# A change to a kernel

A Trainium2 kernel in Tile for eight cores. Each change is traced through the code before it is run; then its result is given, and at the end why.

## The inputs

From the reference program:

~~~python
kernel_name = 'mk_conv_attn_hybrid_d2_conv_nchw128_043e4c'
def setup_float32(seed: int = 0):
    np.random.seed(seed)
    _w = jnp.asarray
    def _rec_inputs():
        import jax
        import jax.numpy as jnp
        _gk = jax.random.key(0)
        x = -0.0005207 + 1.001 * jax.random.normal(jax.random.fold_in(_gk, 1), (4, 128, 64, 64), jnp.float32)
        return x
    x = _rec_inputs()
    def _L0_conv_setup():
        import jax, jax.numpy as jnp
        import numpy as np
        B, C, H, W = (4, 128, 64, 64)
        CQ = C // 2
        key = jax.random.key(0)
        ks = jax.random.split(key, 7)
        std = float(np.sqrt(2.0 / C))
        return {'x': jax.random.normal(ks[0], (B, C, H, W), dtype=jnp.float32), 'Wq': jax.random.normal(ks[1], (CQ, C), dtype=jnp.float32) * std, 'bq': jnp.zeros((CQ,), dtype=jnp.float32), 'Wk': jax.random.normal(ks[2], (CQ, C), dtype=jnp.float32) * std, 'bk': jnp.zeros((CQ,), dtype=jnp.float32), 'Wv': jax.random.normal(ks[3], (C, C), dtype=jnp.float32) * std, 'bv': jnp.zeros((C,), dtype=jnp.float32)}
    _L0_conv_all = _L0_conv_setup()
    _L0_conv_in = {k: v for k, v in _L0_conv_all.items() if k in ('Wq', 'bq', 'Wk', 'bk', 'Wv', 'bv', )}
    del _L0_conv_all
    def _L1_attn_setup():
        import jax, jax.numpy as jnp
        import numpy as np
        B, T, C = (4, 4096, 128)
        key = jax.random.key(0)
        k1, k2, k3, k4 = jax.random.split(key, 4)
        x = jax.random.normal(k1, (B, T, C), dtype=jnp.float32)
        s = 1.0 / np.sqrt(C)
        Wq = jax.random.normal(k2, (C, C), dtype=jnp.float32) * s
        Wk = jax.random.normal(k3, (C, C), dtype=jnp.float32) * s
        Wv = jax.random.normal(k4, (C, C), dtype=jnp.float32) * s
        return {'x': x, 'Wq': Wq, 'Wk': Wk, 'Wv': Wv}
    _L1_attn_all = _L1_attn_setup()
    _L1_attn_in = {k: v for k, v in _L1_attn_all.items() if k in ('Wq', 'Wk', 'Wv', )}
    del _L1_attn_all
    def _L1_ffn_setup():
        import jax, jax.numpy as jnp
        import numpy as np
        BN_EPS = 1e-05
        key = jax.random.key(0)
        k1, k2, k3 = jax.random.split(key, 3)
        B, T, I, H = (64, 2048, 128, 128)
        x = jax.random.normal(k1, (B, T, I), dtype=jnp.float32)
        W = jax.random.normal(k2, (H, I), dtype=jnp.float32) * (1.0 / np.sqrt(I))
        V = jnp.linalg.qr(jax.random.normal(k3, (H, H), dtype=jnp.float32))[0]
        gamma = jnp.ones((H,), dtype=jnp.float32)
        beta = jnp.zeros((H,), dtype=jnp.float32)
        return {'x': x, 'W': W, 'V': V, 'gamma': gamma, 'beta': beta}
    _L1_ffn_all = _L1_ffn_setup()
    _L1_ffn_in = {k: v for k, v in _L1_ffn_all.items() if k in ('W', 'V', 'gamma', 'beta', )}
    del _L1_ffn_all
    return {
        "x": x,
        "L0_conv_Wq": _L0_conv_in["Wq"],
        "L0_conv_bq": _L0_conv_in["bq"],
        "L0_conv_Wk": _L0_conv_in["Wk"],
        "L0_conv_bk": _L0_conv_in["bk"],
        "L0_conv_Wv": _L0_conv_in["Wv"],
        "L0_conv_bv": _L0_conv_in["bv"],
        "L1_attn_Wq": _L1_attn_in["Wq"],
        "L1_attn_Wk": _L1_attn_in["Wk"],
        "L1_attn_Wv": _L1_attn_in["Wv"],
        "L1_ffn_W": _L1_ffn_in["W"],
        "L1_ffn_V": _L1_ffn_in["V"],
        "L1_ffn_gamma": _L1_ffn_in["gamma"],
        "L1_ffn_beta": _L1_ffn_in["beta"],
    }
def setup_inputs():
    return {k: jnp.asarray(v).astype(jnp.bfloat16) for k, v in setup_float32(0).items()}
~~~

## The kernel

This version passes the check below. Parts that the changes do not touch are left out, as marked.

~~~python
from contextlib import ExitStack
import ml_dtypes
import numpy as np
from concourse import bass, mybir
from concourse.libnrt import PhysicalAddress, get_dma_mask_from_physical, logical_to_physical_core_id
BF = mybir.dt.bfloat16
F32 = mybir.dt.float32
ALU = mybir.AluOpType
ACTF = mybir.ActivationFunctionType
AX = mybir.AxisListType
POOL = mybir.EngineType.Pool
GROUPS = [list(range(8))]
NEG = -30000.0
LOK, HIK = 1e-29, 1e30
VBOUND = 1.1
BOUNDC = 32.0
SHIFT = 36.0
CFACT = 1.9
NDVE = 6
PE, ACT, DVE = mybir.EngineType.PE, mybir.EngineType.Activation, mybir.EngineType.DVE
SCALE1 = float(1.0 / np.sqrt(128.0))
def input_shard_spec():
    return {}
def _route(arm, rank):
    logical = arm.logical - arm.logical % 8 + rank
    phys = logical_to_physical_core_id(logical, arm.node_id_4, trn_type="TRN2")
    pa = PhysicalAddress.from_phys(phys)
    return pa, get_dma_mask_from_physical(int(arm) % 128, phys)
def kernel(tc, ins, outs):
    nc = tc.nc
    out = outs[0]
    V, S, T, G = nc.vector, nc.scalar, nc.tensor, nc.gpsimd
# ... lines 33 to 38 left out
    cb_d = nc.inline_tensor(np.concatenate([eye, tri01, np.ones((128, 128))], 1).astype(bf), "cb")
    grp = np.kron(np.eye(32), np.full((4, 4), 0.25))
    sel = np.zeros((128, 4))
    sel[0:32] = np.kron(np.ones((8, 1)), np.eye(4)) / 8.0
    cf_d = nc.inline_tensor(np.concatenate([grp, eye, sel], 1).astype(np.float32), "cf")
    ca_d = nc.inline_tensor(np.concatenate([grp * (NDVE / 8.0), np.full((128, 128), -CFACT / 128.0)], 1).astype(np.float32), "ca")
    pc = np.zeros((2, 128, 2), np.float32)
    pc[1, :, 0] = 1.0
    pc[0, :, 1] = -1e20
    pc_d = nc.inline_tensor(pc, "pc")
    with ExitStack() as es:
        cst = es.enter_context(tc.sbuf_pool(name="cst", bufs=1))
        wk_stack = es.enter_context(ExitStack())
        wk = wk_stack.enter_context(tc.sbuf_pool(name="wk", bufs=4))
        ps_stack = es.enter_context(ExitStack())
        psS = ps_stack.enter_context(tc.psum_pool(name="psS", bufs=2))
        psO = ps_stack.enter_context(tc.psum_pool(name="psO", bufs=1))
        psM = ps_stack.enter_context(tc.psum_pool(name="psM", bufs=2))
        warm = cst.tile([128, 2], F32, name="warm")
        V.memset(warm[:], 0.0)
        S.activation(warm[:, 1:2], warm[:, 0:1], ACTF.Exp)
        xq = [cst.tile([128, 1024], BF, name=f"xq{i}") for i in range(4)]
        xs = [xq[i // 2][:, (i % 2) * 512:(i % 2) * 512 + 512] for i in range(8)]
# ... lines 62 to 66 left out
        cb = cst.tile([128, 384], BF, name="cb_s")
        cf = cst.tile([128, 260], F32, name="cf_s")
        ca = cst.tile([128, 256], F32, name="ca_s")
        pcs = cst.tile([128, 2], F32, name="pc_s")
        wqk = cst.tile([128, 128], BF, name="wqk")
# ... lines 72 to 77 left out
        grpd, negm = ca[:, 0:128], ca[:, 128:256]
        identb, tris, ones_b = cb[:, 0:128], cb[:, 128:256], cb[:, 256:384]
        grps, identf, sels = cf[:, 0:128], cf[:, 128:256], cf[0:32, 256:260]
        wnat = {}
        for i, n in enumerate(["L0_conv_Wv", "L1_attn_Wq", "L1_attn_Wk", "L1_attn_Wv", "L1_ffn_W", "L1_ffn_V"]):
            wnat[n] = cst.tile([128, 128], BF, name="n_" + n)
        G.dma_start(out=wnat["L0_conv_Wv"][:], in_=ins["L0_conv_Wv"][:, :])
        vecs = cst.tile([128, 4], BF, name="vecs")
# ... lines 86 to 88 left out
        bvrow = cst.tile([1, 128], BF, name="bvrow")
# ... lines 90 to 94 left out
        wsz = [384] * 5 + [128]
        q0 = [cst.tile([128, wsz[w]], BF, name=f"q0_{w}") for w in range(6)]
        ksub = cst.tile([64, 256], BF, name="ksub")
        qsub = cst.tile([64, 128], BF, name="qsub")
        negc = cst.tile([128, 2], F32, name="negc")
        k0 = [cst.tile([128, 256], BF, name=f"k0_{i}") for i in range(8)]
        v0 = [cst.tile([128, 4, 132], BF, name=f"v0_{i}") for i in range(8)]
        xT = [cst.tile([128, 4, 128], F32, name=f"xT{w}") for w in range(4)]
        t1 = [cst.tile([128, 4, 128], F32, name=f"t1_{w}") for w in range(4)]
        xl = [[cst.tile([128, 1024], BF, name=f"xl{o}_{w}") for w in range(4)] for o in range(2)]
        vm = [cst.tile([128, 512], BF, name=f"vm{w}") for w in range(4)]
        qp = [cst.tile([128, 512], BF, name=f"qp{w}") for w in range(4)]
        x2 = [cst.tile([128, 2, 264], BF, name=f"x2_{w}") for w in range(4)]
        t2T = [cst.tile([128, 512], F32, name=f"t2T{w}") for w in range(4)]
        tails = cst.tile([128, 64], BF, name="tails")
        rtail = cst.tile([128, 72], BF, name="rtail")
        lsum = cst.tile([128, 33], F32, name="lsum")
        wst = cst.tile([128, 8, 6], F32, name="wst")
        stS = cst.tile([4, 128], F32, name="stS")
        stR = cst.tile([32, 128], F32, name="stR")
        res = [cst.tile([128, 512], BF, name=f"res{w}") for w in range(4)]
        allo = [cst.tile([128, 8, 512], BF, name=f"allo{w}") for w in range(4)]
        mhalf = cst.tile([128, 4], F32, name="mhalf")
        onef = cst.tile([1, 128], F32, name="onef")
        gbb = cst.tile([128, 128], F32, name="gbb")
        vbb = cst.tile([128, 128], F32, name="vbb")
        amat = cst.tile([128, 128], BF, name="amat")
        wv1 = cst.tile([128, 129], BF, name="wv1")
        wfs = cst.tile([128, 128], F32, name="wfs")
        wfT = cst.tile([128, 128], BF, name="wfT")
        vT4 = cst.tile([128, 128], BF, name="vT4")
        vrow = cst.tile([128, 1], F32, name="vrow")
        g5 = cst.tile([128, 2], F32, name="g5")
        st4 = cst.tile([128, 4], F32, name="st4")
        wkT = cst.tile([128, 192], BF, name="wkT")
# ... lines 130 to 139 left out
        def rstd(out_ap, var_ap, n):
            t = wk.tile([128, n], F32, name="vpe", tag=f"vpe{n}")
            tv = t[:].unsqueeze(2) if len(var_ap.shape) == 3 else t[:]
            mh = mhalf[:, 0:n].unsqueeze(2) if len(var_ap.shape) == 3 else mhalf[:, 0:n]
            V.tensor_scalar(tv, var_ap, 1e-5, None, ALU.add)
            G.tensor_tensor(out_ap, tv, mh, ALU.pow)
        def pe_T(src_ap, dt=BF, ident=None, shape=(128, 128)):
            t = psM.tile([shape[1], shape[0]], dt, name="mT", tag="m")
            T.transpose(t[:], src_ap, identb if ident is None else ident)
            return t
        head = ExitStack()
        head.enter_context(tc.manual_schedule(engines={PE, ACT, DVE}))
        gst = cst.tile([128, NDVE, 6], F32, name="gst")
        sa = cst.tile([128, 2, 8 - NDVE], F32, name="sa")
        junk = cst.tile([128, 512], BF, name="junk")
# ... lines 155 to 160 left out
        wqTf = cst.tile([128, 128], F32, name="wqTf")
        wkTf = cst.tile([128, 64], F32, name="wkTf")
        wvTf = cst.tile([128, 128], F32, name="wvTf")
# ... lines 164 to 167 left out
        def heat(n):
            for _ in range(n):
                t = psO.tile([128, 512], F32, name="heat", tag="O1")
                T.matmul(t[:, 0:384], lhsT=identb, rhs=cb[:], start=True, stop=True)
        heat(4)
        gmv = cst.tile([128, 4], F32, name="gmv")
        V.tensor_reduce(gmv[:, 2:4], sa[:], AX.X, ALU.add)
        V.bn_aggr(gmv[:, 0:2], gst[:])
        V.scalar_tensor_tensor(gmv[:, 1:2], gmv[:, 0:1], gmv[:, 0:1], gmv[:, 1:2], ALU.mult, ALU.add)
        V.scalar_tensor_tensor(gmv[:, 0:2], gmv[:, 2:4], 1.0 / (512 * NDVE), gmv[:, 0:2], ALU.mult, ALU.add)
        vecf = cst.tile([128, 4], F32, name="vecf")
        G.tensor_copy(vecf[:], vecs[:])
        pg = psM.tile([128, 2], F32, name="pg", tag="m")
        T.matmul(pg[:], lhsT=grpd, rhs=gmv[:, 0:2], start=True, stop=True)
        heat(4)
        gna = cst.tile([128, 4], F32, name="gna")
        gg = cst.tile([128, 2], F32, name="gg")
# ... lines 185 to 189 left out
        wqT = cst.tile([128, 128], BF, name="wqT")
        wvT = cst.tile([128, 128], BF, name="wvT")
# ... lines 192 to 196 left out
        qb = cst.tile([128, 1], F32, name="qb")
        def q_proj(w, eng=None):
            p = psM.tile([128, 512], F32, name="pq", tag="m")
            n = wsz[w] // 128
            t = 3 * w
            while t < 3 * w + n:
                e = min(3 * w + n, (t // 4 + 1) * 4)
                T.matmul(p[:, (t - 3 * w) * 128:(e - 3 * w) * 128], lhsT=wqT[:], rhs=xs[t // 4][:, (t % 4) * 128:(t % 4) * 128 + (e - t) * 128],
                         start=t == 3 * w, stop=e == 3 * w + n)
                t = e
            if eng is S:
                S.activation(q0[w][:], p[:, 0:wsz[w]], ACTF.Identity, bias=qb[:])
            else:
                V.tensor_scalar(q0[w][:], p[:, 0:wsz[w]], qb[:], None, ALU.add)
        def k_proj(i, eng=None):
            p = psM.tile([128, 256], F32, name="pk", tag="m")
            xi = xs[i].rearrange("c (a r t) -> c a r t", r=2, t=128)
            for r in range(2):
                T.matmul(p[:].rearrange("c (a t) -> c a t", t=128), lhsT=wkT[:, 64 * r:64 * r + 128], rhs=xi[:, :, r, :], start=r == 0, stop=r == 1)
            if eng is S:
                S.copy(k0[i][:], p[:])
            else:
                V.tensor_copy(k0[i][:], p[:])
        def v_proj(i):
            p = psM.tile([128, 4, 128], F32, name="pv", tag="m")
            for j in range(4):
                T.matmul(p[:, j, :], lhsT=xs[i][:, j * 128:(j + 1) * 128], rhs=wvT[:], start=(j == 0), stop=(j == 3))
            V.tensor_copy(v0[i][:, :, 0:128], p[:])
        def x_T(w):
            p = psM.tile([128, 4, 128], F32, name="pxT", tag="m")
            for j in range(4):
                T.matmul(p[:, j, :], lhsT=xs[w][:, j * 128:(j + 1) * 128], rhs=identb, start=(j == 0), stop=(j == 3))
            V.tensor_tensor(xT[w][:], p[:], vbb[:, None, :].to_broadcast([128, 4, 128]), ALU.add)
        p = psS.tile([128, 2, 512], F32, name="pks", tag="S")
# ... lines 231 to 240 left out
        p = psO.tile([128, 512], F32, name="pmx", tag="O0")
        T.matmul(p[:, 0:256], lhsT=qsub[:], rhs=ksub[:], start=True, stop=True)
        V.tensor_reduce(negc[:, 0:1], p[:, 0:256], AX.X, ALU.max)
        p = psO.tile([128, 512], F32, name="pnc", tag="O1")
        T.matmul(p[:, 0:1], lhsT=negm, rhs=negc[:, 0:1], start=True, stop=True)
        V.tensor_copy(negc[:, 1:2], p[:, 0:1])
        v_proj(0)
        k_proj(1)
        v_proj(1)
        head.close()
        def prep_bias():
            G.tensor_scalar(gbb[:], gbb[:], gb, None, ALU.mult)
            bvf = cst.tile([1, 128], F32, name="bvf")
            G.tensor_copy(bvf[:], bvrow[:])
            pvb = psM.tile([128, 128], F32, name="pvb", tag="m")
            T.matmul(pvb[:], lhsT=gbb[:], rhs=wvTf[:], start=True, stop=False)
            T.matmul(pvb[:], lhsT=onef[:], rhs=bvf[:], start=False, stop=True)
            V.tensor_copy(vbb[:], pvb[:])
        def prep_attn():
            sh = {}
            for n in ["L1_attn_Wq", "L1_attn_Wk", "L1_attn_Wv"]:
                f = wk.tile([128, 1], F32, name="c0", tag="c0")
                V.tensor_copy(f[:], wnat[n][:, 0:1])
                sh[n] = cst.tile([128, 128], BF, name="sh_" + n)
                V.tensor_scalar(sh[n][:], wnat[n][:], f[:], None, ALU.subtract)
            pA = psM.tile([128, 128], F32, name="pA", tag="m")
            T.matmul(pA[:], lhsT=sh["L1_attn_Wq"][:], rhs=sh["L1_attn_Wk"][:], start=True, stop=True)
            V.tensor_scalar(amat[:], pA[:], SCALE1, None, ALU.mult)
            t = pe_T(sh["L1_attn_Wv"][:])
            V.tensor_copy(wv1[:, 0:128], t[:])
        def prep_ffn():
            f = wk.tile([128, 1], F32, name="c0", tag="c0")
            V.tensor_copy(f[:], wnat["L1_ffn_W"][:, 0:1])
            V.tensor_scalar(wfs[:], wnat["L1_ffn_W"][:], f[:], None, ALU.subtract)
            wfb = cst.tile([128, 128], BF, name="wfb")
# ... lines 276 to 280 left out
            vT = cst.tile([128, 128], BF, name="vT")
            V.tensor_copy(vT[:], t[:])
            V.tensor_reduce(vrow[:], wnat["L1_ffn_V"][:], AX.X, ALU.add)
            pG = psM.tile([128, 128], F32, name="pG", tag="m")
# ... lines 285 to 295 left out
        def l0_qk(w, g):
            s = psS.tile([128, 2, 512], F32, name="S", tag="S")
            p = wk.tile([128, 2, 512], BF, name="P", tag="P", bufs=5)
            m, n = (1, 384) if w < 5 else (4, 128)
            for a in range(m):
                for r in range(2):
                    kt = 2 * (m * g + a) + r
                    T.matmul(s[:, r, a * n:(a + 1) * n], lhsT=k0[kt // 4][64 * r:64 * r + 64, (kt % 4) // 2 * 128:(kt % 4) // 2 * 128 + 128],
                             rhs=q0[w][64 * r:64 * r + 64, :], start=a == 0, stop=a == m - 1)
            S.activation(p[:, :, 0:m * n], s[:, :, 0:m * n], ACTF.Exp, bias=negc[:, 1:2])
            return p
        def l0_pv(w, g, p, o):
            m, n = (1, 3) if w < 5 else (4, 1)
            for a in range(m):
                for r in range(2):
                    kt = 2 * (m * g + a) + r
                    for j in range(n):
                        for h in range(2):
                            T.matmul(o[h][:, j * 129:(j + 1) * 129], lhsT=p[64 * h:64 * h + 64, r, (a * n + j) * 128:(a * n + j + 1) * 128],
                                     rhs=v0[kt // 4][64 * h:64 * h + 64, kt % 4, 0:129], start=(kt == 0 and j == 0), stop=(kt == 31 and j == n - 1))
        def l0_epi_a(lw, o):
            n = wsz[lw] // 128
            sb = wk.tile([128, 3, 129], F32, name="osb", tag="osb", bufs=2)
            sbf = sb[:].rearrange("c j f -> c (j f)")[:, 0:n * 129]
            with tc.high_priority():
                V.tensor_copy(sbf, o[0][:, 0:n * 129])
                V.tensor_tensor(sbf, sbf, o[1][:, 0:n * 129], ALU.add)
            V.tensor_copy(lsum[:, 3 * lw:3 * lw + n].unsqueeze(2), sb[:, 0:n, 128:129])
            rl = wk.tile([128, 3], F32, name="rl", tag="rl")
            V.reciprocal(rl[:, 0:n], lsum[:, 3 * lw:3 * lw + n])
            mv = wk.tile([128, 3, 2], F32, name="lmv", tag="lmv")
            for j in range(n):
                b = 3 * lw + j
                tt = t1[b // 4][:, b % 4, :]
                V.scalar_tensor_tensor(tt, sb[:, j, 0:128], rl[:, j:j + 1], xT[b // 4][:, b % 4, :], ALU.mult, ALU.add)
                st = wk.tile([128, 6], F32, name="lst", tag="lst")
                V.bn_stats(st[:], tt)
                V.bn_aggr(mv[:, j, :], st[:])
            rs = wk.tile([128, 3], F32, name="lrs", tag="lrs")
            rstd(rs[:, 0:n].unsqueeze(2), mv[:, 0:n, 1:2], n)
            for j in range(n):
                b = 3 * lw + j
                me = xl[0][b // 4]
                V.tensor_scalar(me[:, (b % 4) * 128:(b % 4 + 1) * 128], t1[b // 4][:, b % 4, :], mv[:, j, 0:1], rs[:, j:j + 1], ALU.subtract, ALU.mult)
                G.memset(me[:, (b % 4) * 128:(b % 4) * 128 + 1], 1.0)
        def l0_epi_b(w):
            me = xl[0][w]
            t = psM.tile([128, 512], BF, name="mT4", tag="m")
            for j in range(4):
                T.transpose(t[:, j * 128:(j + 1) * 128], me[:, j * 128:(j + 1) * 128], identb)
            V.tensor_copy(me[:, 512:1024], t[:])
            for arm in tc.SwitchCoreId([POOL], n=128):
                pa, mask = _route(arm, arm.logical % 8 ^ 1)
                cc.remote_dma(xl[1][w][:], me[:], remote_sem=sem_x[w], pid=pa.pnc, routing_id=pa.rid, dma_engine_mask=mask)
        def l1_vm(w):
            cc.wait_inc(sem_x[w], 16, acquire=[xl[1][w][:]])
            V.tensor_scalar(vm[w][:], xl[1][w][:, 0:512], pcs[:, 0:1], None, ALU.mult)
        def l1_q(w):
            p = psM.tile([128, 512], F32, name="pq1", tag="m")
            T.matmul(p[:], lhsT=amat[:], rhs=xl[0][w][:, 512:1024], start=True, stop=True)
            V.tensor_copy(qp[w][:], p[:])
            sq = wk.tile([128, 512], BF, name="sq", tag="sq")
            V.tensor_tensor(sq[:], qp[w][:], qp[w][:], ALU.mult)
            return sq
        def l1_qb(w, sq):
            p = psM.tile([128, 512], F32, name="pn", tag="m")
            T.matmul(p[:], lhsT=ones_b, rhs=sq[:], start=True, stop=True)
            V.tensor_scalar(qp[w][0:1, :], p[0:1, :], -64.0 / BOUNDC, SHIFT - 0.5 * BOUNDC, ALU.mult, ALU.add)
        def l1_units(b):
            u = [[(0, 2 * b, 0, "tri"), (1, 2 * b, 0, "par"), (1, 2 * b + 1, 0, "par"), (0, 2 * b + 1, 128, "tri")]]
            for i in range(b):
                u.append([(0, 2 * i, 0, None), (1, 2 * i, 0, None), (0, 2 * i + 1, 0, None), (1, 2 * i + 1, 0, None)])
            return u
        def l1_qk(b, unit):
            w, c = b // 2, (b % 2) * 256
            s = psS.tile([128, 1024], F32, name="S1", tag="S")
            p = wk.tile([128, 1536], BF, name="P1", tag="P1")
# ... lines 373 to 381 left out
            return p
        def l1_pv(unit, p, u, first, last):
            for h, (who, kt, c0, mask) in enumerate(unit):
                src = vm[kt // 4] if mask == "par" else xl[who][kt // 4]
                vx = src[:, (kt % 4) * 128:(kt % 4 + 1) * 128]
                T.matmul(u[:, c0:256], lhsT=vx, rhs=p[:, h * 256:h * 256 + 256 - c0], start=first and h == 0, stop=last and h == 3)
        def l1_epi_a(b, u):
            w, c = b // 2, 2 * (b % 2)
            us = wk.tile([128, 256], BF, name="us", tag="us")
            V.tensor_copy(us[:], u[:])
            return us
        def l1_epi_b(b, us):
            w, c = b // 2, 2 * (b % 2)
            x2n = wk.tile([128, 2, 128], BF, name="x2n", tag="x2n")
            t2 = wk.tile([128, 2, 128], F32, name="t2", tag="t2")
            t2b = wk.tile([128, 2, 128], BF, name="t2b", tag="t2b")
            rl = wk.tile([128, 2], F32, name="rl", tag="rl")
            mv = wk.tile([128, 2, 2], F32, name="lmv2", tag="lmv2")
            o = psM.tile([128, 2, 256], F32, name="po1", tag="m")
# ... lines 401 to 405 left out
            for j in range(2):
                V.scalar_tensor_tensor(t2[:, j, :], o[:, j, 0:128], rl[:, j:j + 1], t1[w][:, c + j, :], ALU.mult, ALU.add)
                st = wk.tile([128, 6], F32, name="lst", tag="lst")
                V.bn_stats(st[:], t2[:, j, :])
                V.bn_aggr(mv[:, j, :], st[:])
            rs = wk.tile([128, 2], F32, name="lrs2", tag="lrs2")
# ... lines 412 to 417 left out
        def l1_epi_c(b, x2n, t2b):
            w, hb = b // 2, b % 2
            t = psM.tile([128, 256], BF, name="mT2", tag="m")
            for j in range(2):
                T.transpose(t[:, j * 128:(j + 1) * 128], x2n[:, j, :], identb)
            V.tensor_copy(x2[w][:, hb, 8:264], t[:])
            G.tensor_copy(tails[:, 8 * b:8 * b + 8], x2[w][:, hb, 256:264])
            p = psM.tile([128, 256], F32, name="pwx", tag="m")
            T.matmul(p[:], lhsT=wfT[:], rhs=x2[w][:, hb, 8:264], start=True, stop=True)
            V.bn_stats(wst[:, b, :], p[:])
        def l1_epi_d(b, t2b):
            w, hb = b // 2, b % 2
            t = psM.tile([128, 256], BF, name="mT2", tag="m")
            for j in range(2):
                T.transpose(t[:, j * 128:(j + 1) * 128], t2b[:, j, :], identb)
            V.tensor_scalar(t2T[w][:, hb * 256:hb * 256 + 256], t[:], 0.5, None, ALU.add)
        prog = [(0, w, g) for w in range(6) for g in range(16 if w < 5 else 4)]
# ... lines 435 to 437 left out
        def do_qk(item):
            layer, w, g = item
            return l0_qk(w, g) if layer == 0 else l1_qk(w, g[0])
        later = {}
        def defer(i, fn):
            later.setdefault(i, []).append(fn)
        for i in range(2, 8):
            defer(2 * (i - 2), lambda i=i: k_proj(i))
            defer(2 * (i - 2) + 1, lambda i=i: v_proj(i))
        defer(12, prep_bias)
        defer(13, lambda: x_T(0))
        for w in range(1, 4):
            defer(16 + 3 * w, lambda w=w: x_T(w))
        for w in range(1, 6):
            defer(16 * w - 8, lambda w=w: q_proj(w))
        defer(38, prep_attn)
        defer(54, prep_ffn)
        for w, at in enumerate([32, 48, 64, 84]):
            at2 = at + (9 if w < 3 else 7)
            defer(at + (6 if w < 3 else 4), lambda w=w: l0_epi_b(w))
            box = {}
            defer(at2, lambda w=w, box=box: box.update(sq=l1_q(w)))
            defer(at2 + 2, lambda w=w, box=box: l1_qb(w, box["sq"]))
            defer(at + 12, lambda w=w: l1_vm(w))
        region = es.enter_context(ExitStack())
        acc = None
# ... lines 464 to 466 left out
        for i, item in enumerate(prog):
# ... lines 468 to 471 left out
            if layer == 0:
                last = g == (15 if w < 5 else 3)
                if g == 0:
                    acc = [psO.tile([128, 512], F32, name=f"O{b}", tag=f"O{b}") for b in range(2)]
# ... lines 476 to 478 left out
            else:
                unit, first, last = g
                if first:
                    nu += 1
                    acc = psO.tile([128, 256], F32, name="U", tag=f"O{nu % 2}")
# ... lines 484 to 492 left out
        for i in sorted(k for k in later if k < n + 9):
            for fn in later.pop(i):
                fn()
        region.close()
        ok = cst.tile([128, 33], F32, name="ok")
        ok2 = cst.tile([128, 33], F32, name="ok2")
        wmv = cst.tile([128, 2], F32, name="wmv")
# ... lines 500 to 519 left out
        t = psM.tile([128, 4], F32, name="mst2", tag="m")
        T.matmul(t[:], lhsT=stR[:], rhs=sels, start=True, stop=True)
        bn = cst.tile([128, 8], F32, name="bn")
        V.tensor_copy(bn[:, 0:4], t[:])
# ... lines 524 to 527 left out
        wff = cst.tile([128, 128], BF, name="wff")
        V.tensor_scalar(wff[:, 1:128], wfs[:, 1:128], bn[:, 6:7], None, ALU.mult)
        V.scalar_tensor_tensor(wff[:, 0:1], bn[:, 0:1], bn[:, 6:7], g5[:, 1:2], ALU.mult, ALU.subtract)
        t = pe_T(wff[:])
        wT2 = cst.tile([128, 128], BF, name="wT2")
# ... lines 533 to 535 left out
        lzb = cst.tile([128, 1], BF, name="lzb")
        V.tensor_copy(lzb[:], pcs[:, 1:2])
        cnt_f = cst.tile([128, 1], F32, name="cnt_f")
        V.tensor_scalar(cnt_f[:], bn[:, 2:3], 32.9, None, ALU.is_lt)
        onec = cst.tile([128, 1], F32, name="onec")
        V.memset(onec[:], 1.0)
        t = psM.tile([1, 1], F32, name="pbad", tag="m")
        T.matmul(t[:], lhsT=cnt_f[:], rhs=onec[:], start=True, stop=True)
        bad_i = cst.tile([1, 1], mybir.dt.int32, name="bad_i")
        V.tensor_copy(bad_i[:], t[:])
        ps_stack.close()
        ov = out.rearrange("b c h w -> c b (h w)").rearrange("c b (s q t) -> c b s q t", q=2, t=256)
        def gather(w):
            av = allo[w][:].rearrange("c (b q) (s t) -> c b q s t", q=2, t=256)
            for arm in tc.SwitchCoreId([POOL, mybir.EngineType.SP], n=128):
                r = arm.logical % 8
                if r:
                    pa, mask = _route(arm, 0)
                    cc.remote_dma(allo[w][:, r, :], res[w][:], remote_sem=sem_o[w], pid=pa.pnc, routing_id=pa.rid, dma_engine_mask=mask)
                else:
                    cnt = sum(bin(_route_from(arm, i)).count("1") for i in range(1, 8))
                    nc.sync.dma_start(out=ov[:, 0, 2 * w:2 * w + 2, 0, :], in_=res[w][:].rearrange("c (s t) -> c s t", t=256))
                    cc.wait_inc(sem_o[w], cnt, acquire=[allo[w][:]])
                    for s in range(2):
                        nc.sync.dma_start(out=ov[:, 1:4, 2 * w + s, 0, :], in_=av[:, 1:4, 0, s])
                        nc.sync.dma_start(out=ov[:, :, 2 * w + s, 1, :], in_=av[:, :, 1, s])
        psz_stack = es.enter_context(ExitStack())
        psZ = psz_stack.enter_context(tc.psum_pool(name="psZ", bufs=2, reuse_waits="tile"))
        u = [None] * 4
        z = [[None, None] for _ in range(4)]
        def w_part(w, tau):
            zt = psZ.tile([128, 512], F32, name=f"z{w}", tag=f"z{w}")
            z[w][tau % 2] = zt
            T.matmul(zt[:, 0:128].rearrange("c (s l) -> c s l", s=2), lhsT=wT2[:],
                     rhs=x2[w][:, :, 8 + tau:8 + tau + 253:4], start=True, stop=tau == -8)
            if w == 0 and tau in (-5, -1):
                lane = 1 if tau == -5 else 0
                T.matmul(zt[:, lane:lane + 1], lhsT=ones_b, rhs=lzb[:], start=False, stop=False)
        order = es.enter_context(ExitStack())
        order.enter_context(tc.manual_schedule(engines={PE, ACT}))
        for half in range(2):
            ws = (2 * half, 2 * half + 1)
            for w in ws:
                w_part(w, -8)
            for tau in range(-8, 4):
                for w in ws:
# ... lines 582 to 584 left out
                    un = wk.tile([128, 128], BF, name="u", tag=f"u{w}")
# ... lines 586 to 599 left out
def _route_from(arm, rank):
    phys = logical_to_physical_core_id(arm.logical - arm.logical % 8 + rank, arm.node_id_4, trn_type="TRN2")
    return get_dma_mask_from_physical(phys, int(arm) % 128)
def _exact(tc, ins, out, wnat, vecf, bvrow, grps, identb, identf, mhalf, bufs):
    nc = tc.nc
    V, S, T, G = nc.vector, nc.scalar, nc.tensor, nc.gpsimd
    X, Q, K, VT = bufs
    iota_d = nc.inline_tensor(np.tile(np.arange(512, dtype=np.float32), (128, 1)), "fb_iota")
    thr_d = nc.inline_tensor((np.arange(128)[:, None] - 512.0 * np.arange(8)[None, :]).astype(np.float32), "fb_thr")
    t1_d = nc.dram_tensor("fb_t1", [128, 4096], F32)
    xh_d = nc.dram_tensor("fb_xh", [128, 4096], BF)
    x2_d = nc.dram_tensor("fb_x2", [128, 4 * 4096], BF)
    t2_d = nc.dram_tensor("fb_t2", [128, 4 * 4096], F32)
    ws_d = nc.dram_tensor("fb_ws", [128, 4 * 48], F32)
    xin = ins["x"].rearrange("b c h w -> b c (h w)")
    with tc.sbuf_pool(name="fbc", bufs=1) as c, tc.sbuf_pool(name="fbw", bufs=1) as w, tc.psum_pool(name="fbp", bufs=1) as pp:
        Ss = c.tile([128, 4096], F32, name="fS")
        P = c.tile([128, 4096], BF, name="fP")
        iota = c.tile([128, 512], F32, name="fiota")
        thr = c.tile([128, 8], F32, name="fthr")
        nc.sync.dma_start(out=iota[:], in_=iota_d[:, :])
        wT = {}
        for i, n in enumerate(["L0_conv_Wq", "L0_conv_Wk", "L0_conv_Wv", "L1_attn_Wq", "L1_attn_Wk", "L1_attn_Wv"]):
            r = 64 if i < 2 else 128
            src = c.tile([r, 128], BF, name=f"fw{i}")
            nc.sync.dma_start(out=src[:], in_=ins[n][:, :])
            p = pp.tile([128, r], BF, name="fpt", tag="t")
            T.transpose(p[:], src[:], identb[0:r, 0:r])
            wT[n] = c.tile([128, r], F32, name=f"fwT{i}")
            V.tensor_copy(wT[n][:], p[:])
        p = pp.tile([128, 128], BF, name="fpt", tag="t")
        T.transpose(p[:], wnat["L1_ffn_W"][:], identb)
        wfF = c.tile([128, 128], BF, name="fwfF")
        V.tensor_copy(wfF[:], p[:])
        bk = c.tile([64, 1], BF, name="fbk")
        nc.sync.dma_start(out=bk[:], in_=ins["L0_conv_bk"][:].rearrange("(p o) -> p o", o=1))
        onef = c.tile([1, 128], F32, name="fone")
        V.memset(onef[:], 1.0)
        bvf = c.tile([1, 128], F32, name="fbv")
        V.tensor_copy(bvf[:], bvrow[:])
        bqk = c.tile([64, 2], F32, name="fbqk")
        V.tensor_copy(bqk[:, 0:1], vecf[0:64, 0:1])
        V.tensor_copy(bqk[:, 1:2], bk[:])
        wb = [c.tile([128, 128], BF, name=f"fwb{i}") for i in range(3)]
        ab = c.tile([128, 2], F32, name="fab")
        bias = c.tile([128, 2], F32, name="fbias")
        vrow = c.tile([128, 128], F32, name="fvrow")
        def rsq(dst, var, eps):
            t = w.tile([128, 1], F32, name="fv", tag="fv")
            V.tensor_scalar(t[:], var, eps, None, ALU.add)
            G.tensor_tensor(dst, t[:], mhalf[:, 0:1], ALU.pow)
        def project(n, r, dst, i, b):
            p = pp.tile([128, 512], F32, name="fpp", tag="p", bufs=2)
            T.matmul(p[0:r, :], lhsT=wb[i][:, 0:r], rhs=X[:, n * 512:(n + 1) * 512], start=True, stop=True)
            V.tensor_scalar(dst[0:r, n * 512:(n + 1) * 512], p[0:r, :], b, None, ALU.add)
        def values(j):
            p = pp.tile([128, 512], F32, name="fpp", tag="p", bufs=2)
            T.matmul(p[:, 0:128], lhsT=X[:, j * 128:(j + 1) * 128], rhs=wb[2][:], start=True, stop=True)
            V.tensor_tensor(VT[:, j * 128:(j + 1) * 128], p[:, 0:128], vrow[:], ALU.add)
        def attend(iq, r, scale, causal):
            qt = w.tile([128, 128], BF, name="fq", tag="fq")
            V.tensor_copy(qt[0:r, :], Q[0:r, bass.ds(iq, 128)])
            for n in range(8):
                p = pp.tile([128, 512], F32, name="fpp", tag="p", bufs=2)
                T.matmul(p[:], lhsT=qt[0:r, :], rhs=K[0:r, n * 512:(n + 1) * 512], start=True, stop=True)
                if causal:
                    pen = w.tile([128, 512], F32, name="fpen", tag="fpen")
# ... lines 667 to 672 left out
            m = w.tile([128, 2], F32, name="fm", tag="fm")
# ... lines 674 to 676 left out
            l = w.tile([128, 1], F32, name="fl", tag="fl")
            V.tensor_reduce(l[:], P[:], AX.X, ALU.add)
            V.reciprocal(l[:], l[:])
            o = pp.tile([128, 128], F32, name="fo", tag="o")
            for j in range(32):
                p = pp.tile([128, 128], BF, name="fpt", tag="t")
                T.transpose(p[:], P[:, j * 128:(j + 1) * 128], identb)
                pt = w.tile([128, 128], BF, name="fPT", tag="fPT", bufs=2)
# ... lines 685 to 687 left out
        def norm(t, dst):
            st = w.tile([128, 6], F32, name="fst", tag="fst")
            mv = w.tile([128, 3], F32, name="fmv", tag="fmv")
            V.bn_stats(st[:], t)
            V.bn_aggr(mv[:, 0:2], st[:])
            rsq(mv[:, 2:3], mv[:, 1:2], 1e-5)
            V.tensor_scalar(dst, t, mv[:, 0:1], mv[:, 2:3], ALU.subtract, ALU.mult)
        def turn(src, dt, ident):
            p = pp.tile([128, 128], dt, name="ftu", tag="u")
            T.transpose(p[:], src, ident)
            d = w.tile([128, 128], dt, name="ftd", tag="ftd" + str(dt))
            V.tensor_copy(d[:], p[:])
            return d
        with tc.For_i(0, 4, 1) as ib:
            nc.sync.dma_start(out=X[:].rearrange("c (o t) -> c o t", o=1), in_=xin[bass.ds(ib, 1), :, :].rearrange("o c t -> c o t"))
            st = w.tile([128, 8, 6], F32, name="fgst", tag="fgst")
            for n in range(8):
                V.bn_stats(st[:, n, :], X[:, n * 512:(n + 1) * 512])
            mv = w.tile([128, 4], F32, name="fgmv", tag="fgmv")
            V.bn_aggr(mv[:, 0:2], st[:])
            V.scalar_tensor_tensor(mv[:, 1:2], mv[:, 0:1], mv[:, 0:1], mv[:, 1:2], ALU.mult, ALU.add)
            p = pp.tile([128, 512], F32, name="fpp", tag="p", bufs=2)
# ... lines 710 to 715 left out
            for i, n in enumerate(["L0_conv_Wq", "L0_conv_Wk", "L0_conv_Wv"]):
                r = 64 if i < 2 else 128
                V.tensor_scalar(wb[i][:, 0:r], wT[n][:], ab[:, 0:1], None, ALU.mult)
                if i < 2:
                    p = pp.tile([128, 512], F32, name="fpp", tag="p", bufs=2)
                    T.matmul(p[0:64, 0:1], lhsT=wT[n][:], rhs=ab[:, 1:2], start=True, stop=True)
                    V.tensor_tensor(bias[0:64, i:i + 1], p[0:64, 0:1], bqk[:, i:i + 1], ALU.add)
            gbb = w.tile([128, 128], F32, name="fgbb", tag="fgbb")
            V.memset(gbb[:], 1.0)
            V.tensor_scalar(gbb[:], gbb[:], ab[:, 1:2], None, ALU.mult)
            p = pp.tile([128, 512], F32, name="fpp", tag="p", bufs=2)
# ... lines 727 to 734 left out
            with tc.For_i(0, 4096, 128) as iq:
                o, l = attend(iq, 64, 1.0, False)
                xc = w.tile([128, 128], BF, name="fxc", tag="fxc")
                V.tensor_copy(xc[:], X[:, bass.ds(iq, 128)])
                xt = turn(xc[:], BF, identb)
                t1 = w.tile([128, 128], F32, name="ft1", tag="ft1")
                V.scalar_tensor_tensor(t1[:], o[:], l[:], xt[:], ALU.mult, ALU.add)
                nc.sync.dma_start(out=t1_d[:, bass.ds(iq, 128)], in_=t1[:])
                xn = w.tile([128, 128], BF, name="fxn", tag="fxn")
# ... lines 744 to 757 left out
            with tc.For_i(0, 4096, 128) as iq:
                o, l = attend(iq, 128, SCALE1, True)
                t1 = w.tile([128, 128], F32, name="ft1", tag="ft1")
                nc.sync.dma_start(out=t1[:], in_=t1_d[:, bass.ds(iq, 128)])
                t2 = w.tile([128, 128], F32, name="ft2", tag="ft2")
                V.scalar_tensor_tensor(t2[:], o[:], l[:], t1[:], ALU.mult, ALU.add)
                xn = w.tile([128, 128], BF, name="fxn", tag="fxn")
# ... lines 765 to 771 left out
            st = w.tile([128, 8, 6], F32, name="fgst", tag="fgst")
            for n in range(8):
                p = pp.tile([128, 512], F32, name="fpp", tag="p", bufs=2)
# ... lines 775 to 777 left out
        sta = w.tile([128, 32, 6], F32, name="fsta", tag="fsta")
        nc.sync.dma_start(out=sta[:].rearrange("c n s -> c (n s)"), in_=ws_d[:, :])
        mv = w.tile([128, 4], F32, name="fbmv", tag="fbmv")
# ... lines 781 to 784 left out
        vF = c.tile([128, 128], F32, name="fvF")
        vT = c.tile([128, 128], F32, name="fvT")
        V.tensor_copy(vF[:], wnat["L1_ffn_V"][:])
        p = pp.tile([128, 128], F32, name="ftu", tag="u")
        T.transpose(p[:], vF[:], identf)
        V.tensor_copy(vT[:], p[:])
        y = c.tile([128, 4], F32, name="fy")
# ... lines 792 to 795 left out
        with tc.For_i(0, 4096, 64) as it:
            xc = w.tile([128, 4, 64], BF, name="fsx", tag="fsx")
            tt = w.tile([128, 4, 64], F32, name="fs2", tag="fs2")
            nc.sync.dma_start(out=xc[:], in_=x2v[:, :, bass.ds(it, 64)])
            nc.sync.dma_start(out=tt[:], in_=t2v[:, :, bass.ds(it, 64)])
            p = pp.tile([128, 512], F32, name="fpp", tag="p", bufs=2)
            T.matmul(p[:, 0:256], lhsT=wfF[:], rhs=xc[:].rearrange("c b t -> c (b t)"), start=True, stop=True)
            z = w.tile([128, 4, 64], F32, name="fz", tag="fz")
            V.tensor_scalar(z[:].rearrange("c b t -> c (b t)"), p[:, 0:256], mv[:, 2:3], mv[:, 3:4], ALU.mult, ALU.subtract)
            r = w.tile([128, 4, 64], BF, name="fr", tag="fr")
            for k in range(64):
                ps = pp.tile([128, 4], F32, name="fps", tag="s")
                T.matmul(ps[:], lhsT=vT[:], rhs=y[:], start=True, stop=True)
                a = w.tile([128, 4], F32, name="fa", tag="fa", bufs=2)
# ... lines 810 to 815 left out
~~~

## The check

Each version is built for the chip and then run in the instruction-level simulator with its race detector on. The run must end, and the outputs must be finite and agree with the reference within bounds. A version can fail by a data race, a semaphore race, a deadlock, NaN or inf, wrong values, a read of memory that it has not written, or a refusal by the build. The simulator fills memory that was never written with NaN and refuses most reads of bytes that still belong to an earlier tile. Tile gives a tile its slot at its first write; tiles of one tag take their slots in the order in which the code first writes them, while other ready work may be reordered; a deadlock over slots is found when the kernel is built. The race detector takes semaphore waits and drains, with what follows from them, as order. Queue order serves between TensorE's matmuls and transposes, except in the row-tile case below; on another engine it does not order a compute instruction's write after an earlier compute instruction's read, whatever the distance. It also counts as data races, when nothing orders them, two engines on one PSUM bank and 32-partition quadrant, reads included; two matmuls from different row tiles of one tiling mode into one bank and quadrant; and two Pool instructions in which different Q7 cores both read or both write the same 16 partitions, the cores being counted from each operand's start partition. A wait on an engine's compute instruction covers its earlier compute instructions. Most reads of SBUF or PSUM bytes last written under another tensor's name are refused, padding included.

## Change 1, to the kernel above

~~~diff
--- before.py
+++ after.py
@@ -41,7 +41,7 @@
     sel = np.zeros((128, 4))
     sel[0:32] = np.kron(np.ones((8, 1)), np.eye(4)) / 8.0
     cf_d = nc.inline_tensor(np.concatenate([grp, eye, sel], 1).astype(np.float32), "cf")
-    ca_d = nc.inline_tensor(np.concatenate([grp * (NDVE / 8.0), np.full((128, 128), -CFACT / 128.0)], 1).astype(np.float32), "ca")
+    ca_d = nc.inline_tensor((grp * (NDVE / 8.0)).astype(np.float32), "ca")
     pc = np.zeros((2, 128, 2), np.float32)
     pc[1, :, 0] = 1.0
     pc[0, :, 1] = -1e20
@@ -66,7 +66,7 @@
             eng.dma_start(out=xq[i][:].rearrange("c (s t) -> c s t", t=256), in_=src.rearrange("o c s q t -> c (o s q) t"))
         cb = cst.tile([128, 384], BF, name="cb_s")
         cf = cst.tile([128, 260], F32, name="cf_s")
-        ca = cst.tile([128, 256], F32, name="ca_s")
+        ca = cst.tile([128, 128], F32, name="ca_s")
         pcs = cst.tile([128, 2], F32, name="pc_s")
         wqk = cst.tile([128, 128], BF, name="wqk")
         nc.scalar.dma_start(out=wqk[0:64, :], in_=ins["L0_conv_Wq"][:, :])
@@ -75,7 +75,7 @@
         nc.sync.dma_start(out=ca[:], in_=ca_d[:, :])
         nc.sync.dma_start(out=cf[:], in_=cf_d[:, :])
         nc.sync.dma_start(out=pcs[:], in_=pc_d[bass.ds(par_sp, 1), :, :].rearrange("o p f -> p (o f)"))
-        grpd, negm = ca[:, 0:128], ca[:, 128:256]
+        grpd = ca[:]
         identb, tris, ones_b = cb[:, 0:128], cb[:, 128:256], cb[:, 256:384]
         grps, identf, sels = cf[:, 0:128], cf[:, 128:256], cf[0:32, 256:260]
         wnat = {}
@@ -92,11 +92,11 @@
         G.dma_start(out=vecs[:, 2:3], in_=ins["L1_ffn_beta"][:].rearrange("(p o) -> p o", o=1))
         for n in ["L1_attn_Wq", "L1_attn_Wk", "L1_attn_Wv", "L1_ffn_W", "L1_ffn_V"]:
             nc.sync.dma_start(out=wnat[n][:], in_=ins[n][:, :])
-        wsz = [384] * 5 + [128]
-        q0 = [cst.tile([128, wsz[w]], BF, name=f"q0_{w}") for w in range(6)]
+        q0 = [cst.tile([128, 256], BF, name=f"q0_{w}") for w in range(8)]
         ksub = cst.tile([64, 256], BF, name="ksub")
         qsub = cst.tile([64, 128], BF, name="qsub")
-        negc = cst.tile([128, 2], F32, name="negc")
+        negc = cst.tile([128, 1], F32, name="negc")
+        mxb = cst.tile([128, 1], BF, name="mxb")
         k0 = [cst.tile([128, 256], BF, name=f"k0_{i}") for i in range(8)]
         v0 = [cst.tile([128, 4, 132], BF, name=f"v0_{i}") for i in range(8)]
         xT = [cst.tile([128, 4, 128], F32, name=f"xT{w}") for w in range(4)]
@@ -165,11 +165,11 @@
         S.copy(wkTf[:], tq[:, 64:128])
         tv = pe_T(wnat["L0_conv_Wv"][:])
         S.copy(wvTf[:], tv[:])
-        def heat(n):
+        def heat(t, n):
             for _ in range(n):
-                t = psO.tile([128, 512], F32, name="heat", tag="O1")
-                T.matmul(t[:, 0:384], lhsT=identb, rhs=cb[:], start=True, stop=True)
-        heat(4)
+                T.matmul(t, lhsT=identb, rhs=cb[:], start=True, stop=True)
+        ht = psO.tile([128, 512], F32, name="heat", tag="O1")
+        heat(ht[:, 0:384], 6)
         gmv = cst.tile([128, 4], F32, name="gmv")
         V.tensor_reduce(gmv[:, 2:4], sa[:], AX.X, ALU.add)
         V.bn_aggr(gmv[:, 0:2], gst[:])
@@ -179,7 +179,7 @@
         G.tensor_copy(vecf[:], vecs[:])
         pg = psM.tile([128, 2], F32, name="pg", tag="m")
         T.matmul(pg[:], lhsT=grpd, rhs=gmv[:, 0:2], start=True, stop=True)
-        heat(4)
+        heat(ht[:, 0:384], 6)
         gna = cst.tile([128, 4], F32, name="gna")
         gg = cst.tile([128, 2], F32, name="gg")
         V.tensor_copy(gg[:], pg[:])
@@ -196,18 +196,12 @@
         S.activation(wvT[:], wvTf[:], ACTF.Copy, scale=ga)
         qb = cst.tile([128, 1], F32, name="qb")
         def q_proj(w, eng=None):
-            p = psM.tile([128, 512], F32, name="pq", tag="m")
-            n = wsz[w] // 128
-            t = 3 * w
-            while t < 3 * w + n:
-                e = min(3 * w + n, (t // 4 + 1) * 4)
-                T.matmul(p[:, (t - 3 * w) * 128:(e - 3 * w) * 128], lhsT=wqT[:], rhs=xs[t // 4][:, (t % 4) * 128:(t % 4) * 128 + (e - t) * 128],
-                         start=t == 3 * w, stop=e == 3 * w + n)
-                t = e
+            p = psM.tile([128, 256], F32, name="pq", tag="m")
+            T.matmul(p[:], lhsT=wqT[:], rhs=xs[w // 2][:, (w % 2) * 256:(w % 2) * 256 + 256], start=True, stop=True)
             if eng is S:
-                S.activation(q0[w][:], p[:, 0:wsz[w]], ACTF.Identity, bias=qb[:])
+                S.activation(q0[w][:], p[:], ACTF.Identity, bias=qb[:])
             else:
-                V.tensor_scalar(q0[w][:], p[:, 0:wsz[w]], qb[:], None, ALU.add)
+                V.tensor_scalar(q0[w][:], p[:], qb[:], None, ALU.add)
         def k_proj(i, eng=None):
             p = psM.tile([128, 256], F32, name="pk", tag="m")
             xi = xs[i].rearrange("c (a r t) -> c a r t", r=2, t=128)
@@ -240,13 +234,14 @@
         k_proj(0, S)
         p = psO.tile([128, 512], F32, name="pmx", tag="O0")
         T.matmul(p[:, 0:256], lhsT=qsub[:], rhs=ksub[:], start=True, stop=True)
-        V.tensor_reduce(negc[:, 0:1], p[:, 0:256], AX.X, ALU.max)
+        V.tensor_reduce(mxb[:], p[:, 0:256], AX.X, ALU.max)
         p = psO.tile([128, 512], F32, name="pnc", tag="O1")
-        T.matmul(p[:, 0:1], lhsT=negm, rhs=negc[:, 0:1], start=True, stop=True)
-        V.tensor_copy(negc[:, 1:2], p[:, 0:1])
+        T.matmul(p[:, 0:1], lhsT=ones_b, rhs=mxb[:], start=True, stop=True)
+        V.tensor_scalar(negc[:], p[:, 0:1], -CFACT / 128.0, None, ALU.mult)
         v_proj(0)
         k_proj(1)
         v_proj(1)
+        k_proj(2)
         head.close()
         def prep_bias():
             G.tensor_scalar(gbb[:], gbb[:], gb, None, ALU.mult)
@@ -296,16 +291,16 @@
         def l0_qk(w, g):
             s = psS.tile([128, 2, 512], F32, name="S", tag="S")
             p = wk.tile([128, 2, 512], BF, name="P", tag="P", bufs=5)
-            m, n = (1, 384) if w < 5 else (4, 128)
+            m, n = 2, 256
             for a in range(m):
                 for r in range(2):
                     kt = 2 * (m * g + a) + r
                     T.matmul(s[:, r, a * n:(a + 1) * n], lhsT=k0[kt // 4][64 * r:64 * r + 64, (kt % 4) // 2 * 128:(kt % 4) // 2 * 128 + 128],
                              rhs=q0[w][64 * r:64 * r + 64, :], start=a == 0, stop=a == m - 1)
-            S.activation(p[:, :, 0:m * n], s[:, :, 0:m * n], ACTF.Exp, bias=negc[:, 1:2])
+            S.activation(p[:, :, 0:m * n], s[:, :, 0:m * n], ACTF.Exp, bias=negc[:])
             return p
         def l0_pv(w, g, p, o):
-            m, n = (1, 3) if w < 5 else (4, 1)
+            m, n = 2, 2
             for a in range(m):
                 for r in range(2):
                     kt = 2 * (m * g + a) + r
@@ -314,27 +309,27 @@
                             T.matmul(o[h][:, j * 129:(j + 1) * 129], lhsT=p[64 * h:64 * h + 64, r, (a * n + j) * 128:(a * n + j + 1) * 128],
                                      rhs=v0[kt // 4][64 * h:64 * h + 64, kt % 4, 0:129], start=(kt == 0 and j == 0), stop=(kt == 31 and j == n - 1))
         def l0_epi_a(lw, o):
-            n = wsz[lw] // 128
-            sb = wk.tile([128, 3, 129], F32, name="osb", tag="osb", bufs=2)
+            n = 2
+            sb = wk.tile([128, 2, 129], F32, name="osb", tag="osb", bufs=2)
             sbf = sb[:].rearrange("c j f -> c (j f)")[:, 0:n * 129]
             with tc.high_priority():
                 V.tensor_copy(sbf, o[0][:, 0:n * 129])
                 V.tensor_tensor(sbf, sbf, o[1][:, 0:n * 129], ALU.add)
-            V.tensor_copy(lsum[:, 3 * lw:3 * lw + n].unsqueeze(2), sb[:, 0:n, 128:129])
-            rl = wk.tile([128, 3], F32, name="rl", tag="rl")
-            V.reciprocal(rl[:, 0:n], lsum[:, 3 * lw:3 * lw + n])
-            mv = wk.tile([128, 3, 2], F32, name="lmv", tag="lmv")
+            V.tensor_copy(lsum[:, 2 * lw:2 * lw + n].unsqueeze(2), sb[:, 0:n, 128:129])
+            rl = wk.tile([128, 2], F32, name="rl", tag="rl")
+            V.reciprocal(rl[:, 0:n], lsum[:, 2 * lw:2 * lw + n])
+            mv = wk.tile([128, 2, 2], F32, name="lmv", tag="lmv")
             for j in range(n):
-                b = 3 * lw + j
+                b = 2 * lw + j
                 tt = t1[b // 4][:, b % 4, :]
                 V.scalar_tensor_tensor(tt, sb[:, j, 0:128], rl[:, j:j + 1], xT[b // 4][:, b % 4, :], ALU.mult, ALU.add)
                 st = wk.tile([128, 6], F32, name="lst", tag="lst")
                 V.bn_stats(st[:], tt)
                 V.bn_aggr(mv[:, j, :], st[:])
-            rs = wk.tile([128, 3], F32, name="lrs", tag="lrs")
+            rs = wk.tile([128, 2], F32, name="lrs", tag="lrs")
             rstd(rs[:, 0:n].unsqueeze(2), mv[:, 0:n, 1:2], n)
             for j in range(n):
-                b = 3 * lw + j
+                b = 2 * lw + j
                 me = xl[0][b // 4]
                 V.tensor_scalar(me[:, (b % 4) * 128:(b % 4 + 1) * 128], t1[b // 4][:, b % 4, :], mv[:, j, 0:1], rs[:, j:j + 1], ALU.subtract, ALU.mult)
                 G.memset(me[:, (b % 4) * 128:(b % 4) * 128 + 1], 1.0)
@@ -431,7 +426,7 @@
             for j in range(2):
                 T.transpose(t[:, j * 128:(j + 1) * 128], t2b[:, j, :], identb)
             V.tensor_scalar(t2T[w][:, hb * 256:hb * 256 + 256], t[:], 0.5, None, ALU.add)
-        prog = [(0, w, g) for w in range(6) for g in range(16 if w < 5 else 4)]
+        prog = [(0, w, g) for w in range(8) for g in range(8)]
         for b in [4, 0, 5, 1, 3, 2, 7, 6]:
             us = l1_units(b)
             prog += [(1, b, (u, i == 0, i == len(us) - 1)) for i, u in enumerate(us)]
@@ -442,22 +437,22 @@
         def defer(i, fn):
             later.setdefault(i, []).append(fn)
         for i in range(2, 8):
-            defer(2 * (i - 2), lambda i=i: k_proj(i))
-            defer(2 * (i - 2) + 1, lambda i=i: v_proj(i))
-        defer(12, prep_bias)
-        defer(13, lambda: x_T(0))
+            defer(i - 2, lambda i=i: k_proj(i + 1) if i < 7 else None)
+            defer(i - 2, lambda i=i: v_proj(i))
+        defer(5, prep_bias)
+        defer(6, lambda: x_T(0))
         for w in range(1, 4):
-            defer(16 + 3 * w, lambda w=w: x_T(w))
-        for w in range(1, 6):
-            defer(16 * w - 8, lambda w=w: q_proj(w))
-        defer(38, prep_attn)
-        defer(54, prep_ffn)
-        for w, at in enumerate([32, 48, 64, 84]):
-            at2 = at + (9 if w < 3 else 7)
-            defer(at + (6 if w < 3 else 4), lambda w=w: l0_epi_b(w))
+            defer(16 * w - 4, lambda w=w: x_T(w))
+        defer(3, lambda: q_proj(1))
+        for w in range(2, 8):
+            defer(8 * w - 6, lambda w=w: q_proj(w))
+        defer(11, prep_attn)
+        defer(34, prep_ffn)
+        for w, at in enumerate([16, 32, 48, 64]):
+            defer(at + 4, lambda w=w: l0_epi_b(w))
             box = {}
-            defer(at2, lambda w=w, box=box: box.update(sq=l1_q(w)))
-            defer(at2 + 2, lambda w=w, box=box: l1_qb(w, box["sq"]))
+            defer(at + 6, lambda w=w, box=box: box.update(sq=l1_q(w)))
+            defer(at + 8, lambda w=w, box=box: l1_qb(w, box["sq"]))
             defer(at + 12, lambda w=w: l1_vm(w))
         region = es.enter_context(ExitStack())
         acc = None
@@ -470,7 +465,7 @@
                 pend.append(do_qk(prog[i + 2]))
             p = pend.pop(0)
             if layer == 0:
-                last = g == (15 if w < 5 else 3)
+                last = g == 7
                 if g == 0:
                     acc = [psO.tile([128, 512], F32, name=f"O{b}", tag=f"O{b}") for b in range(2)]
                 l0_pv(w, g, p, acc)
@@ -490,9 +485,14 @@
                     defer(i + 5 if w != 6 else n + 9, lambda b=w, box=box: l1_epi_d(b, box["r"][1]))
             for fn in later.pop(i, []):
                 fn()
+        tail = es.enter_context(ExitStack())
+        tail.enter_context(tc.manual_schedule(engines={PE}))
+        hot = psS.tile([128, 2, 512], F32, name="hot", tag="S")[:, 0, 0:384]
         for i in sorted(k for k in later if k < n + 9):
             for fn in later.pop(i):
                 fn()
+            if i == n + 3:
+                heat(hot, 3)
         region.close()
         ok = cst.tile([128, 33], F32, name="ok")
         ok2 = cst.tile([128, 33], F32, name="ok2")
@@ -517,6 +517,7 @@
         cc.wait_inc(sem_t, 16, acquire=[rtail[:]])
         for fn in later.pop(n + 9):
             fn()
+        heat(hot, 4)
         t = psM.tile([128, 4], F32, name="mst2", tag="m")
         T.matmul(t[:], lhsT=stR[:], rhs=sels, start=True, stop=True)
         bn = cst.tile([128, 8], F32, name="bn")
@@ -528,7 +529,9 @@
         wff = cst.tile([128, 128], BF, name="wff")
         V.tensor_scalar(wff[:, 1:128], wfs[:, 1:128], bn[:, 6:7], None, ALU.mult)
         V.scalar_tensor_tensor(wff[:, 0:1], bn[:, 0:1], bn[:, 6:7], g5[:, 1:2], ALU.mult, ALU.subtract)
+        heat(hot, 7)
         t = pe_T(wff[:])
+        heat(hot, 2)
         wT2 = cst.tile([128, 128], BF, name="wT2")
         V.tensor_copy(wT2[:], t[:])
         for w in range(4):
@@ -543,6 +546,7 @@
         T.matmul(t[:], lhsT=cnt_f[:], rhs=onec[:], start=True, stop=True)
         bad_i = cst.tile([1, 1], mybir.dt.int32, name="bad_i")
         V.tensor_copy(bad_i[:], t[:])
+        tail.close()
         ps_stack.close()
         ov = out.rearrange("b c h w -> c b (h w)").rearrange("c b (s q t) -> c b s q t", q=2, t=256)
         def gather(w):
@@ -573,8 +577,7 @@
                 T.matmul(zt[:, lane:lane + 1], lhsT=ones_b, rhs=lzb[:], start=False, stop=False)
         order = es.enter_context(ExitStack())
         order.enter_context(tc.manual_schedule(engines={PE, ACT}))
-        for half in range(2):
-            ws = (2 * half, 2 * half + 1)
+        for ws in [(0, 1, 2, 3)]:
             for w in ws:
                 w_part(w, -8)
             for tau in range(-8, 4):
~~~

### Trace

1. Hunks in diff order.
- `ca_d`, `ca`: 256 columns become 128; `negm` goes, `grpd = ca[:]`.
- `wsz` goes; `q0` is eight tiles of 256 columns; `negc` is [128, 1]; new `mxb`, bf16 [128, 1].
- `heat` takes an AP; one tile `ht` (psO, tag O1) serves two bursts of 6.
- `q_proj`: one 256-column matmul.
- The max bound: reduce into `mxb`, matmul with `ones_b`, scale on VectorE; `k_proj(2)` joins the head.
- `l0_qk`: m, n = 2, 256; `l0_pv`: m, n = 2, 2; `l0_epi_a`: n = 2, b = 2*lw + j.
- `prog`: 8 by 8 layer-0 items; all `defer` indices move.
- `tail`: manual PE order, tile `hot` (psS, tag S), heat bursts until `tail.close()`.
- Last loop: one pass over four w instead of two halves.

2. Constants. `ca_d` is [128, 128] and `ca` matches. `grpd` was columns 0:128 and now is the whole tile, with the same values. The only printed reader of `negm` was the removed matmul. Lines 231 to 240 are left out, so another use of `wsz` or `negm` there cannot be ruled out on the page.

3. `ht`. First write is in the first burst, one slot at O1 with bufs=1. Does another O1 tile fall between the bursts? The printed lines between them allocate only `pg` from psM. The next printed O1 tile is `pnc`, coded after the second burst, so `ht` can be released first. The output is 384 fp32, 1536 bytes, within a 2 KiB bank; operands are bf16 [128, 128] and [128, 384]. Repeated writes stay on TensorE with the same full-height array tile, and the Trainium skill's PSUM page says matmul writes land in issue order. No reader exists.

4. The bound. `V.tensor_reduce(mxb[:], p[:, 0:256], AX.X, ALU.max)` reads one PSUM operand and writes bf16 in SBUF. Would a low-precision check refuse it? A maximum selects an element and rounds once; nothing is accumulated in bf16. The Trainium skill does not say what the builder checks here, so some risk stays. The matmul `lhsT=ones_b, rhs=mxb[:]` is bf16 on both sides, and -CFACT/128 times the sum equals the old formula. Rounding is at most about 0.4% per maximum. The shift is one constant for all keys, so it cancels in numerator and `lsum`; the range from LOK to HIK is far wider than this change. `negc[:]` is fp32 [128, 1], written before any Exp of `l0_qk`, so it serves as bias.

5. `q0` by hand. w = 0 reads xs[0] columns 0:256, w = 1 reads 256:512, w = 7 reads xs[3] columns 256:512. Together they cover 16 blocks of 128, as before (5*3 + 1). Bytes: 8*512 = 4096 per partition, against 5*768 + 256 = 4096.

6. `l0_qk`. kt = 2*(2g + a) + r: g = 0 gives 0..3, g = 3 gives 12..15, g = 7 gives 28..31. kt // 4 = g, so unit g needs exactly k0[g]. Output `s[:, r, a*256:(a+1)*256]`: r = 0 and r = 1 are separate banks, so row tile 0 writes only the first and row tile 64 only the second. a = 0 starts and clears the bank's bits; a = 1 without start finds bits clear on columns 256..511 and overwrites. Exp reads all 1024 columns, all written.

7. `l0_pv`. p columns (a*2 + j)*128 in plane r match the queries of block j. o[h] takes columns 0..257, with h fixing both the row tile and the bank. Start is kt = 0, j = 0; j = 1 overwrites on cleared bits; kt = 31 comes at g = 7, a = 1, r = 1, j = 1. `last = g == 7` agrees.

8. Does k0 arrive in time? At trip i, `do_qk(prog[i + 2])` comes before the deferred calls. Trip 0 needs k0[2]: the head now makes it. `later[0]` runs k_proj(3), v_proj(2); trip 1 needs k0[3] and v0[1], both written. Trip 4 needs k0[6], from `later[3]`; trip 5 needs k0[7], from `later[4]`. At `later[5]` the lambda returns None and v_proj(7) runs; v0[7] is read at trip 7.

9. q0 timing. Trip 6 asks for w = 1; q_proj(1) is at 3. Trip 14 asks for w = 2; it is at 10. Trip 54 asks for w = 7; it is at 50.

10. Epilogue of layer 0. lw = 0 ends at trip 7 and reads xT[0] from x_T(0) at 6, after prep_bias at 5. lw = 2 ends at 23, x_T(1) at 12; lw = 4 at 39, x_T(2) at 28; lw = 6 at 55, x_T(3) at 44. `lsum` columns run 0..15, the same sixteen as before. All [128, 2] slices fit their tiles, and `vpe2` is padded per tag.

11. Exchange. l0_epi_b at 20, 36, 52, 68 follows the epilogues of 2w + 1, whose last units are 15, 31, 47, 63. l1_q at 22, 38, 54, 70 reads amat (prep_attn at 11) and the transposes just written. l1_qb is at 24, 40, 56, 72; l1_vm, which holds the wait on sem_x, at 28, 44, 60, 76.

12. Could layer 1 read before the waits? Layer 1 starts at item 64; b = 4 (w = 2) is issued at trip 62, after l1_vm(2) at 60 and l1_qb(2) at 56. Lengths 5, 1, 6, 2, 4, 3, 8, 7 place b = 7 at 85, issued at 83, after l1_vm(3) at 76 and l1_qb(3) at 72. So n = 100. Every received tile is acquired before its first use.

13. `hot`. psS holds 2 slots of 2 banks, psO 2, psM 2: eight banks, unchanged. The first write to `hot` comes after the last S1 tile in code, so it takes a slot once that Exp has read. If n + 3 is no key in `later`, the first burst is skipped and a later one writes first, harmlessly. Nothing reads `hot`. Under PE order, does any burst wait on something coded later? Bursts need only the slot, cb and identb; `pe_T(wff[:])` waits on VectorE work coded before it. No cycle appears.

14. `region.close()` comes while `tail` is still open. Lines 464 to 471 are left out, so whether region holds a schedule context whose closing order matters is not visible. `tail.close()` stands before `ps_stack.close()`.

15. Last loop. psZ has tags z0..z3 with bufs 2: eight one-bank slots, already the whole pool over the two halves. `w_part(w, -8)` for four w fills four slots. Each group starts in its own bank, and the two slots of a tag alternate by tau. Per-w dependencies are unchanged; only interleaving grows, and the `u{w}` tags are separate. The body at lines 582 to 599 is left out, including any use of `half`. The psZ banks that held `hot` are first written by TensorE, in order after the bursts.

16. Weighing. Index ranges, slots, banks and producer order close everywhere on the printed lines. What remains is the bf16 output of the max reduction, the context order of step 14 and the left-out lines of steps 2 and 15, none decided by a printed line. The riskiest new access is the read of k0[g] one trip after its projection, closed by `k_proj(i + 1)` together with `k_proj(2)` in the head. The forecast is a pass, with a build refusal as the likeliest failure.

Verdict before the run: it passes the check (chance of passing: 77 in 100).

### Result

The version passed the check.

## Why change 1 passed

A near version read memory that it had not written, or went out of bounds:

~~~text
concourse.bass_interp.WorkerFailure: Worker process crashed during simulation: 1 (exit code 1), 2 (exit code 1), 3 (exit code 1), 4 (exit code 1), 5 (exit code 1), 6 (exit code 1), 7 (exit code 1), 8 (exit code 1)
Worker 1 raised RuntimeError: Attempt to read data for sbuf tensor xT0_183 (id: 52) accessed memory that's uninitialized
(The other workers' errors are in this exception's `raised`, and on stderr.)
~~~

From that version to this one:

~~~diff
--- before.py
+++ after.py
@@ -440,6 +440,6 @@
             defer(i - 2, lambda i=i: k_proj(i + 1) if i < 7 else None)
             defer(i - 2, lambda i=i: v_proj(i))
-        defer(7, prep_bias)
-        defer(8, lambda: x_T(0))
+        defer(5, prep_bias)
+        defer(6, lambda: x_T(0))
         for w in range(1, 4):
             defer(16 * w - 4, lambda w=w: x_T(w))
@@ -447,5 +447,5 @@
         for w in range(2, 8):
             defer(8 * w - 6, lambda w=w: q_proj(w))
-        defer(26, prep_attn)
+        defer(11, prep_attn)
         defer(34, prep_ffn)
         for w, at in enumerate([16, 32, 48, 64]):
~~~

The near version broke at the first layer-0 epilogue. Its `V.scalar_tensor_tensor(tt, sb[:, j, 0:128], rl[:, j:j + 1], xT[b // 4][:, b % 4, :], ALU.mult, ALU.add)` reads `xT[0]`, and only `x_T(0)` writes that tile. With eight units per w, w = 0 now has its last unit at trip 7, where `last = g == 7`.

The near version had `defer(8, lambda: x_T(0))`. The printed part of the loop places `l0_pv` before `for fn in later.pop(i, [])`; the line that calls `l0_epi_a` is left out. If the epilogue is traced at trip 7, the read of `xT0` precedes its write in the code, so Tile has no writer to make it wait for. The message names exactly that: `sbuf tensor xT0_183` "accessed memory that's uninitialized".

This version has `defer(5, prep_bias)` and `defer(6, lambda: x_T(0))`, so `vbb` is written at trip 5, `xT[0]` at trip 6, and the epilogue reads at trip 7 or later. The rule for this read, that VectorE's read of the never-written `xT0` is refused, comes from the check and the message. `prep_attn` also moved, from 26 to 11, ahead of `l1_q(0)` at trip 22; the message does not concern it.

On a chip. No chip run of this version is shown, and a pass in the simulator leaves that open.

The trace in hindsight. Step 10 decided it: it set lw = 0's end at trip 7 against x_T(0) at 6 and prep_bias at 5, the very margin the near version lacked.

Step 12 holds: order 4, 0, 5, 1, 3, 2 has lengths 5, 1, 6, 2, 4, 3, sum 21, so b = 7 starts at item 85 and is issued at 83; b = 3, with w = 1, starts at item 78 and is issued at 76. Step 13 is inexact: tag S has two slots, so `hot` can take the slot of the S1 tile before the last, and for the slot it need not wait for the last Exp. Steps 14 and 15 count the printed lines 467 and 585 among the left-out ones. None of this changes the verdict.

The pass settles the doubts of steps 4 (bf16 max output) and 14 (context closing order) for the build and simulator. Steps 2, 14 and 15 touched left-out lines; step 10 took the epilogue's trip from an unprinted call.

To carry over. When a change shortens the loop units that precede an epilogue, recompute the trip at which each epilogue first reads a tile and check that the deferred producer is called at an earlier trip, since a read coded before its write has nothing to wait for.
